# A change to a kernel

A Trainium2 kernel in raw Bass. Each change is traced through the code before it is run; then its result is given, and at the end why.

## The inputs

From the reference program:

~~~python
kernel_name = 'mk_prb_d1_jaxref_r8_367c42'
_drawn_inputs = setup_inputs
def setup_inputs(seed: int=0):
    np.random.seed(seed)
    _w = jnp.asarray
    def _L0_attn_setup():
        import jax, jax.numpy as jnp
        import numpy as np
        EMBED_DIM = 128
        NUM_HEADS = 16
        D_K = EMBED_DIM // NUM_HEADS
        B, T = (4, 256)
        key = jax.random.key(seed)
        k_x, k_wqkv, k_wo = jax.random.split(key, 3)
        x = jax.random.normal(k_x, (B, T, EMBED_DIM), dtype=jnp.float32)
        std = np.sqrt(2.0 / EMBED_DIM).astype(np.float32)
        W_qkv = jax.random.normal(k_wqkv, (EMBED_DIM, 3 * EMBED_DIM), dtype=jnp.float32) * std
        b_qkv = jnp.zeros((3 * EMBED_DIM,), dtype=jnp.float32)
        W_o = jax.random.normal(k_wo, (EMBED_DIM, EMBED_DIM), dtype=jnp.float32) * std
        b_o = jnp.zeros((EMBED_DIM,), dtype=jnp.float32)
        return {'x': x, 'W_qkv': W_qkv, 'b_qkv': b_qkv, 'W_o': W_o, 'b_o': b_o}
    _L0_attn_in = _L0_attn_setup()
    def _L0_ffn_setup():
        import jax, jax.numpy as jnp
        import numpy as np
        B, S, D, F, E, K = (2, 256, 128, 256, 8, 2)
        key = jax.random.key(seed)
        ks = jax.random.split(key, 5)
        scale = 0.02
        return {'x': jax.random.normal(ks[0], (B, S, D), dtype=jnp.float32), 'Wg': jax.random.normal(ks[1], (E, D), dtype=jnp.float32) * scale, 'W1': jax.random.normal(ks[2], (E, F, D), dtype=jnp.float32) * scale, 'W2': jax.random.normal(ks[3], (E, F, D), dtype=jnp.float32) * scale, 'W3': jax.random.normal(ks[4], (E, D, F), dtype=jnp.float32) * scale}
    _L0_ffn_in = _L0_ffn_setup()
    _d = {'L0_attn_x': _L0_attn_in['x'], 'L0_attn_W_qkv': _L0_attn_in['W_qkv'], 'L0_attn_b_qkv': _L0_attn_in['b_qkv'], 'L0_attn_W_o': _L0_attn_in['W_o'], 'L0_attn_b_o': _L0_attn_in['b_o'], 'L0_ffn_Wg': _L0_ffn_in['Wg'], 'L0_ffn_W1': _L0_ffn_in['W1'], 'L0_ffn_W2': _L0_ffn_in['W2'], 'L0_ffn_W3': _L0_ffn_in['W3']}
    _x0 = _d['L0_attn_x']
    _d['L0_attn_x'] = jax.random.normal(jax.random.fold_in(jax.random.key(seed), 1), (4, 512, 128), dtype=_x0.dtype)
    del _x0
    return _d
def setup_inputs(seed=0):
    import zlib
    import numpy as np
    out = dict(_drawn_inputs(seed))
    spreads = {'L0_attn_b_qkv': (0.0, 0.1), 'L0_attn_b_o': (0.0, 0.345)}
    factors = {'L0_ffn_Wg': 8.0, 'L0_ffn_W1': 8.0, 'L0_ffn_W2': 8.0, 'L0_ffn_W3': 8.0}
    for name, (base, spread) in spreads.items():
        noise = np.random.default_rng([zlib.crc32(name.encode()), seed]).standard_normal(out[name].shape)
        drawn = base * np.exp(spread * noise) if base else spread * noise
        out[name] = jnp.asarray(drawn.astype(out[name].dtype))
    for name, factor in factors.items():
        out[name] = (out[name] * factor).astype(out[name].dtype)
    return out
~~~

## The kernel

This version passes the check below. Parts that the changes do not touch are left out, as marked.

~~~python
from contextlib import ExitStack
import concourse.bass as bass
from concourse import mybir
ALU = mybir.AluOpType
ACT = mybir.ActivationFunctionType
AX = mybir.AxisListType
F32 = mybir.dt.float32
BF16 = mybir.dt.bfloat16
I32 = mybir.dt.int32
U32 = mybir.dt.uint32
P = 128
HEADS = 16
DK = 8
QUAD = 4
EXPERTS = 8
# ... lines 16 to 18 left out
Q_PART = (0, 0, 0, 1, 1, 2)
K_PART = (0, 1, 2, 0, 1, 0)
TERM_ROWS = len(Q_PART) * DK
SHIFT_ROW = 64
SHIFT_PARTS = 3
VW = 16
ROWS = 96
CHUNKS = (((0, 0, 0),), ((1, 0, 0),), ((0, 1, 0), (0, 3, 384)), ((1, 1, 0), (1, 3, 384)), ((0, 2, 0), (1, 2, 256)))
DIAGONALS = ((0, 512, 5), (1408, 512, 2), (2304, 512, 1))
MAX_GROUPS = tuple((3, c, 1) for c in range(4)) + tuple((2, c, 1) for c in range(4)) + ((1, 0, 2), (1, 2, 2), (0, 0, 4))
NMAX = len(MAX_GROUPS)
NEXP = 2 * len(CHUNKS)
def chunk_of(c, j):
    for n, parts in enumerate(CHUNKS):
# ... lines 33 to 35 left out
def attention_and_experts(nc, x, w_qkv, b_qkv, bqk_t, w_o, b_o, wg_t, w12_t, w3_t, out):
    B, T, D = x.shape
    F = w12_t.shape[2] // 2
    TILES = T // P
    NT = B * TILES
    QUADS = HEADS // QUAD
    STEPS = B * QUADS
    FC = F // P
    SLOTS = NT * P * TOP
    NBLK = SLOTS // P + EXPERTS - 1
    SCALE = float(DK) ** -0.5
    FIRST_FFN = 4
    assert D == P and T == 512 and HEADS * DK == D and FC == 2
    with ExitStack() as ctx:
        def sb(name, shape, dt=F32):
            return ctx.enter_context(nc.sbuf_tensor(name, shape, dt))
        def bank(name):
            return ctx.enter_context(nc.psum_tensor(name, [P, 512], F32))
        def sem(name):
            return ctx.enter_context(nc.semaphore(name))
        qk_dram = nc.dram_tensor("qk_parts_dram", [B, P, 2, 3, T], BF16).ap()
        xs_dram = nc.dram_tensor("sorted_x_dram", [NBLK * P, D], F32).ap()
        ys_dram = nc.dram_tensor("sorted_y_dram", [NBLK * P, D], F32).ap()
        OTS = QUADS + 1
        wqkv = sb("wqkv", [P, 3 * D])
        wvg = sb("wvg", [P, D + EXPERTS])
        wo = sb("wo", [P, D])
        w12 = sb("w12", [P, EXPERTS, 2 * F])
        w3 = sb("w3", [P, EXPERTS, FC, D])
        bq = sb("bq", [P, 2])
        bv_row = sb("bv_row", [P, D])
        bo_row = sb("bo_row", [P, D])
        ident = sb("ident", [P, P])
        ident_bf = sb("ident_bf", [P, P], BF16)
        ones_bf = sb("ones_bf", [P, P], BF16)
        before = sb("before", [P, P], BF16)
        future = sb("future", [P, P], BF16)
        iota_e = sb("iota_e", [P, EXPERTS])
        iota_128 = sb("iota_128", [P, NT])
        iota_blk = sb("iota_blk", [P, NBLK])
        tri_e = sb("tri_e", [P, EXPERTS, EXPERTS])
        zeros = sb("zeros", [P, 1024])
        ones_rows = sb("ones_rows", [SHIFT_PARTS, QUAD * T], BF16)
        xt = sb("xt", [P, NT, D])
        xn = sb("xn", [P, NT, D])
        xa = sb("xa", [P, NT, D])
        xnT = sb("xnT", [P, B, T])
        stats = sb("stats", [P, NT, 6])
        mv = sb("mv", [P, NT, 2])
# ... lines 85 to 91 stand in the diff
        parts = sb("parts", [P, 2, 2, 3, T], BF16)
        qx = sb("qx", [P, QUADS, QUAD, T], BF16)
        kx = sb("kx", [P, QUADS, QUAD, T], BF16)
        v = sb("v", [P, B, TILES, HEADS, VW])
        nmax = sb("nmax", [P, 2, QUAD, TILES])
        nmr_rows = sb("nmr_rows", [TILES * QUAD, 2, P])
        nm_rest = sb("nm_rest", [TILES * QUAD, 2, P])
        nm_parts = sb("nm_parts", [TILES * QUAD, 2, 3, P], BF16)
        probs = sb("probs", [P, 2, NEXP * 512])
        ot = sb("ot", [P, OTS, T])
        rden = sb("rden", [P, HEADS])
        on = xnT[:, 0, :].rearrange("p (i d) -> p i d", i=TILES)
        onT = xnT[:, 1, :]
        sc = sb("sc", [P, NT, EXPERTS])
        mx = sb("mx", [P, NT, 8])
        ix = sb("ix", [P, NT, 8], U32)
        ixf = sb("ixf", [P, NT, TOP])
        onehot = sb("onehot", [P, NT * TOP, EXPERTS], BF16)
# ... lines 110 to 112 left out
        cnt = sb("cnt", [P, EXPERTS], BF16)
        total = sb("total", [P, EXPERTS])
        over = probs[:, 1, 0:EXPERTS * NT].rearrange("p (e t) -> p e t", t=NT)
        rank = probs[:, 1, 512:512 + NT * TOP * EXPERTS].rearrange("p (n e) -> p n e", e=EXPERTS)
        past = probs[:, 1, 1024:1024 + NBLK * EXPERTS].rearrange("p (n e) -> p n e", e=EXPERTS)
        nblk = sb("nblk", [P, EXPERTS])
        first = sb("first", [P, EXPERTS])
        last = sb("last", [P, EXPERTS])
        first128 = sb("first128", [P, EXPERTS])
# ... lines 122 to 126 left out
        NXS = 4
# ... lines 128 to 131 left out
        yg = w12[:, :, :].rearrange("p e (n d) -> p (e n) d", d=D)
        acc = early[:, 5 * 512:6 * 512].rearrange("p (n d) -> p n d", n=4)
        SM = [bank(f"SM{i}") for i in range(2)]
        ST = [bank(f"ST{i}") for i in range(2)]
        PO = bank("PO")
        M = bank("M")
        FH = bank("FH")
        FM = bank("FM")
        s_x = [sem(f"x_in{b}") for b in range(B)]
        s_w = sem("w_in")
        s_wf = sem("ffn_w_in")
        s_const = sem("const_done")
        s_pc = sem("pool_chain")
        s_zero = sem("zeros_done")
        s_wvg = sem("wvg_done")
# ... lines 147 to 163 stand in the diff
        s_max = sem("max_done")
        s_nm = sem("negmax_parts")
        s_st = sem("scoresT_written")
        s_exp = sem("exp_done")
        s_sel = sem("causal_done")
        s_po = sem("pv_written")
        s_poz = sem("pv_cleared")
# ... lines 171 to 181 left out
        s_fx = sem("ffn_mid_read")
# ... lines 183 to 189 left out
        UNITS = NBLK + 4
# ... lines 191 to 194 left out
        for s in range(STEPS):
            if s + AHEAD < STEPS:
                put(NMAX * s + 10, "shift", s + AHEAD)
            put(NMAX * (s + 1) + 4, "pv", s)
        for b in range(B - 1):
            at = NMAX * (QUADS * (b + 1) + 1)
            for i in range(TILES):
                put(at + 1 + 2 * i, "otT", b, i)
            put(at + 9, "onT", b)
            put(at + 10, "wo", b)
        for n in range(NT * TOP):
            put(1 + n, "scatter", n)
        for u in range(UNITS):
            put(NMAX * (FIRST_FFN + u // 5) + (0, 2, 4, 6, 8)[u % 5], "ffn", u)
        done = NMAX * (FIRST_FFN + UNITS // 5 + 1)
        for t in range(NT):
# ... lines 211 to 218 stand in the diff
        for s in range(STEPS + 3):
            for k in range(NMAX):
                if s + AHEAD < STEPS:
                    order.append(("max1", s + AHEAD, k))
                if s < STEPS and k < NEXP:
                    order.append(("exp1", s, k))
# ... lines 225 to 231 stand in the diff
                    table[w[0]](*w[1:])
# ... lines 233 to 245 stand in the diff
                             zeros[:, 0:m * D]).then_inc(s_xz, 16)
            def bounce(b):
                sp.wait_ge(s_rest, 2 * b + 2)
                sp.dma_start(qk_dram[b], parts[:, b % 2]).then_inc(s_bounce[b], 16)
            def quad_in(s):
                b, g = s // QUADS, s % QUADS
                if s >= QUADS:
                    sp.wait_ge(s_st, NEXP * (s - QUADS + 1))
                if g == 0:
                    sp.wait_ge(s_bounce[b], 16)
                if s >= QUADS:
                    sp.dma_start(qx[SHIFT_ROW:SHIFT_ROW + SHIFT_PARTS, g].rearrange("p c t -> p (c t)"),
                                 zeros[0:SHIFT_PARTS, :].bitcast(BF16)).then_inc(s_slot[g], 16)
                src = qk_dram[b].rearrange("(h d) w a t -> w a d h t", d=DK)
                hs = slice(QUAD * g, QUAD * (g + 1))
                for n in range(len(Q_PART)):
                    rows = slice(DK * n, DK * (n + 1))
                    sp.dma_start(qx[rows, g], src[0, Q_PART[n], :, hs]).then_inc(s_slot[g], 16)
                    sp.dma_start(kx[rows, g], src[1, K_PART[n], :, hs]).then_inc(s_slot[g], 16)
            def shift(s):
                g = s % QUADS
                sp.wait_ge(s_nm, s + 1)
# ... lines 268 to 270 left out
            def block_in(n):
                if n == 0:
                    sp.wait_ge(s_xs_out, 16 * NT * TOP)
                if n >= NXS:
                    sp.wait_ge(s_f1, n - NXS + 1)
                sp.dma_start(xs[:, n % NXS, :], xs_dram[n * P:(n + 1) * P, :]).then_inc(s_xs[n % NXS], 16)
            def ffn(u):
# ... lines 278 to 281 left out
                    block_in(u + NXS - 1)
                if u >= 4:
                    sp.wait_ge(s_fx, u + 1)
                    sp.dma_start(ys_dram[(u - 4) * P:(u - 3) * P, :], fx[:, u % 3, 384:512]).then_inc(s_ys[u % 3], 16)
# ... lines 286 to 291 stand in the diff
                if k == 2 and s >= 1 and s + QUADS - 1 < STEPS:
                    quad_in(s + QUADS - 1)
            def rows_out(b):
                sp.wait_ge(s_res, TILES * (b + 1) if b < B - 1 else TILES * (B - 1) + 1)
                ts = slice(TILES * b, TILES * (b + 1))
                sp.dma_start(out_v[:, ts, :], xt[:, ts, :]).then_inc(s_out, 16)
# ... lines 298 to 304 stand in the diff
        def _(pool):
            n_chain = [0]
            def link(ins):
                n_chain[0] += 1
                ins.then_inc(s_pc, 1)
                pool.wait_ge(s_pc, n_chain[0])
            g = nc.gpsimd
# ... lines 312 to 338 stand in the diff
            g.iota(iota_e[:], [[1, EXPERTS]], base=0, channel_multiplier=0, allow_small_or_imprecise_dtypes=True)
            g.iota(iota_128[:], [[P, NT]], base=0, channel_multiplier=0, allow_small_or_imprecise_dtypes=True)
            g.iota(iota_blk[:], [[1, NBLK]], base=0, channel_multiplier=0, allow_small_or_imprecise_dtypes=True)
            link(g.memset(tri_e[:], 1.0))
            g.affine_select(out=tri_e[:], in_=tri_e[:], compare_op=ALU.is_gt, fill=0.0, base=0,
                            pattern=[[1, EXPERTS], [-1, EXPERTS]], channel_multiplier=0).then_inc(s_const, 1)
            def causal(s, pair):
                pool.wait_ge(s_exp, NEXP * s + 5 * (pair + 1))
                for at, _, n in DIAGONALS:
                    base = 2560 * pair + at - at % 512
                    view = probs[:, s % 2, base:base + 512 * n].rearrange("p (a b) -> p a b", b=512)[:, :, at % 512:at % 512 + P]
                    ins = g.affine_select(out=view, in_=view, compare_op=ALU.is_ge, fill=0.0, base=0,
                                          pattern=[[0, n], [1, P]], channel_multiplier=-1)
                ins.then_inc(s_sel, 1)
# ... lines 353 to 359 stand in the diff
                link(g.tensor_tensor(e, r, q[:, 0, :], ALU.subtract))
                link(g.tensor_scalar(q[:, 1, :], e, 1.0, 0.0, ALU.mult, ALU.add))
                g.tensor_tensor(q[:, 2, :], e, q[:, 1, :], ALU.subtract).then_inc(s_nm, 1)
            def scatter(n):
                if n == 0:
                    pool.wait_ge(s_pos, 1)
                    pool.wait_ge(s_xz, 16 * ((NBLK + 7) // 8))
                    pool.wait_ge(s_xn, B)
                g.indirect_dma_start(out=xs_dram[:, :], out_offset=bass.IndirectOffsetOnAxis(ap=pos[:, n:n + 1], axis=0),
                                     in_=xn[:, n // TOP, :], in_offset=None).then_inc(s_xs_out, 16)
            def exp1(s, k):
                if k % 5 == 4:
                    causal(s, k // 5)
            def gather(t):
                if t == 0:
                    for i in range(3):
                        pool.wait_ge(s_ys[i], 16 * len([u for u in range(4, UNITS) if u % 3 == i]))
                for c in range(TOP):
                    n = TOP * t + c
# ... lines 379 to 385 stand in the diff
            act.dma_start(wqkv[:, :], w_qkv).then_inc(s_w, 16)
            act.dma_start(bq[:, :], bqk_t).then_inc(s_w, 16)
            act.dma_start(wvg[:, D:D + EXPERTS], wg_t).then_inc(s_w, 16)
# ... lines 389 to 414 stand in the diff
                if s >= 2 and k == 0:
                    act.wait_ge(s_po, s - 1)
                a.activation(probs[:, s % 2, 512 * k:512 * (k + 1)], ST[n % 2][:, :], ACT.Exp).then_inc(s_exp, 1)
# ... lines 418 to 424 stand in the diff
                    act.wait_ge(s_rest, 2 * B)
                act.wait_ge(s_f1, u + 1)
                if u >= 7:
                    act.wait_ge(s_ys[u % 3], 16 * len(range(4 + (u - 4) % 3, u, 3)))
                a.copy(fx[:, u % 3, :], FM[:, :]).then_inc(s_fx, 1)
                if 1 <= u <= NBLK:
                    act.wait_ge(s_fh, u)
                    if u >= 2:
                        act.wait_ge(s_hid, u - 1)
                    a.activation(th[:, :], FH[:, 0:F], ACT.Tanh, scale=0.5).then_inc(s_th, 1)
            def route():
# ... lines 436 to 444 stand in the diff
            n_chain = [0]
            def link(ins):
                n_chain[0] += 1
                ins.then_inc(s_dc, 1)
                dve.wait_ge(s_dc, n_chain[0])
            e.memset(zeros[:], 0.0).then_inc(s_zero, 1)
            e.memset(ones_rows[:], 1.0).then_inc(s_zero, 1)
            def layer_norm(b):
                ts = slice(TILES * b, TILES * (b + 1))
                dve.wait_ge(s_x[b], 16)
                for t in range(TILES * b, TILES * (b + 1)):
                    ins = e.bn_stats(stats[:, t, :], xt[:, t, :])
                link(ins)
                for t in range(TILES * b, TILES * (b + 1)):
                    ins = e.bn_aggr(mv[:, t, :], stats[:, t, :])
                link(ins)
# ... lines 461 to 522 stand in the diff
                                            in1=xa[:, t, :], op0=ALU.mult, op1=ALU.add))
                last_batch = t >= NT - TILES
                e.scalar_tensor_tensor(out=(xa if last_batch else xt)[:, t, :], in0=yg[:, TOP * t + 1, :],
                                       scalar=prob[:, 1, t:t + 1], in1=acc[:, t % 4, :], op0=ALU.mult,
                                       op1=ALU.add).then_inc(s_acc if last_batch else s_res, 1)
            def ffn(u):
                if 1 <= u <= NBLK:
                    n = u - 1
                    dve.wait_ge(s_th, u)
                    link(e.scalar_tensor_tensor(out=th[:, :], in0=th[:, :], scalar=1.0, in1=FH[:, 0:F],
                                                op0=ALU.add, op1=ALU.mult))
                    if n >= 3:
                        dve.wait_ge(s_f1, n + 1)
                    e.scalar_tensor_tensor(out=hid[:, n % 3, :], in0=th[:, :], scalar=0.5, in1=FH[:, F:2 * F],
# ... lines 537 to 543 stand in the diff
                link(ins)
                e.tensor_tensor(dsc[:, :], mx[:, :, 1], mx[:, :, 0], ALU.subtract).then_inc(s_ds, 1)
                for t in range(NT):
                    ins = e.max_index(ix[:, t, :], mx[:, t, :], sc[:, t, :])
                link(ins)
                link(e.tensor_copy(ixf[:, :, :], ix[:, :, 0:TOP]))
                oh = onehot[:, :, :]
                e.tensor_tensor(oh, ixf[:, :, :].rearrange("p t k -> p (t k)")[:, :, None].to_broadcast([P, NT * TOP, EXPERTS]),
                                iota_e[:, None, :].to_broadcast([P, NT * TOP, EXPERTS]), ALU.is_equal).then_inc(s_oh, 1)
                dve.wait_ge(s_oh, 1)
                with nc.allow_low_precision(reason="counts up to 32 are exact"):
                    e.tensor_reduce(cnt[:, :], oh.rearrange("p n e -> p e n"), AX.X, ALU.add).then_inc(s_oh, 1)
                dve.wait_ge(s_es, 1)
                link(e.tensor_scalar(dsc[:, :], esc[:, :], 1.0, None, ALU.add))
                link(e.reciprocal(prob[:, 0, :], dsc[:, :]))
                e.tensor_tensor(prob[:, 1, :], prob[:, 0, :], esc[:, :], ALU.mult)
                dve.wait_ge(s_rank, 1)
                link(e.tensor_copy(total[:, :], FH[:, NT * TOP * EXPERTS:NT * TOP * EXPERTS + EXPERTS]))
                link(e.tensor_tensor(over[:, :, :], total[:, :, None].to_broadcast([P, EXPERTS, NT]),
                                     iota_128[:, None, :].to_broadcast([P, EXPERTS, NT]), ALU.is_gt))
                link(e.tensor_reduce(nblk[:, :], over[:, :, :], AX.X, ALU.add))
                link(e.tensor_tensor(tri_t[:, :, :], tri_e[:, :, :], nblk[:, None, :].to_broadcast([P, EXPERTS, EXPERTS]), ALU.mult))
                link(e.tensor_reduce(first[:, :], tri_t[:, :, :], AX.X, ALU.add))
                e.tensor_tensor(last[:, :], first[:, :], nblk[:, :], ALU.add)
                link(e.tensor_scalar(first128[:, :], first[:, :], float(P), None, ALU.mult))
                link(e.tensor_tensor(rank[:, :, :], FH[:, 0:NT * TOP * EXPERTS].rearrange("p (n e) -> p n e", e=EXPERTS),
                                     first128[:, None, :].to_broadcast([P, NT * TOP, EXPERTS]), ALU.add))
                link(e.tensor_tensor(rank[:, :, :], rank[:, :, :], oh, ALU.mult))
                link(e.tensor_reduce(posf[:, :], rank[:, :, :], AX.X, ALU.add))
                e.tensor_copy(pos[:, :], posf[:, :]).then_inc(s_pos, 1)
                link(e.tensor_tensor(past[:, :, :], iota_blk[:, :, None].to_broadcast([P, NBLK, EXPERTS]),
                                     last[:, None, :].to_broadcast([P, NBLK, EXPERTS]), ALU.is_ge))
                link(e.tensor_reduce(ebf[:, :], past[:, :, :], AX.X, ALU.add))
                e.tensor_scalar(eb[:, :], ebf[:, :], float(EXPERTS - 1), None, ALU.min).then_inc(s_eb, 1)
            in_order({"ln": layer_norm, "combine": combine, "q": q_read, "k": k_read, "v": v_read, "max1": max1, "shift": shift, "otT": otT, "wo": wo_read,
                      "ffn": ffn, "route": route})
        @block.tensor
# ... lines 581 to 620 stand in the diff
                    pe.wait_ge(s_max, n - 1)
                i, c0, heads = MAX_GROUPS[k]
                w = P * (i + 1)
                bank = SM[n % 2]
                for c in range(heads):
                    t_.matmul(bank[:, w * c:w * (c + 1)], qx[0:ROWS, g, c0 + c, P * i:P * (i + 1)],
                              kx[0:ROWS, g, c0 + c, 0:w], start=(c == 0), stop=False, skip_group_check=True)
                for c in range(heads):
                    at = w * c + P * i
                    ins = t_.matmul(bank[:, at:at + P], ident_bf[:, :], future[:, :], start=False, stop=(c == heads - 1),
# ... lines 631 to 640 stand in the diff
                if k == 0:
                    pe.wait_ge(s_shift[g], 48 * (s // QUADS + 1))
                if n >= 2:
                    pe.wait_ge(s_exp, n - 1)
                for m, (c, j, at) in enumerate(CHUNKS[k % 5]):
                    h = 2 * (k // 5) + c
                    w = T - P * j
                    ins = t_.matmul(ST[n % 2][:, at:at + w], kx[0:ROWS, g, h, P * j:P * (j + 1)],
                                    qx[0:ROWS, g, h, P * j:T], start=(m == 0), stop=True, skip_group_check=True)
                ins.then_inc(s_st, 1)
            def pv(s):
                b, g = s // QUADS, s % QUADS
                pe.wait_ge(s_sel, 2 * (s + 1))
                if s >= 1:
                    pe.wait_ge(s_ot, s)
                if g == 0:
# ... lines 657 to 663 stand in the diff
                        n, at = chunk_of(c, j)
                        o = 512 * n + at
                        ins = t_.matmul(PO[32 * c:32 * c + VW, P * j:T], v[:, b, j, QUAD * g + c, :],
# ... lines 667 to 689 stand in the diff
                for d in range(1, N):
                    t_.matmul(FH[:, d * EXPERTS:N * EXPERTS], ones_bf[:, :], oh[:, 0:(N - d) * EXPERTS],
                              start=False, stop=(d == N - 1), skip_group_check=True)
                t_.matmul(FH[:, N * EXPERTS:(N + 1) * EXPERTS], ones_bf[:, :], cnt[:, :],
                          start=False, stop=True, skip_group_check=True).then_inc(s_rank, 1)
# ... lines 695 to 700 stand in the diff
                    pe.wait_ge(s_fx, u)
                src = xs[:, u % NXS, :]
                if u < NBLK:
                    pe.wait_ge(s_xs[u % NXS], 16 * (u // NXS + 1))
                    ins = t_.transpose(FM[:, 0:P], src, ident[:, :])
                if 3 <= u < NBLK + 3:
                    pe.wait_ge(s_hid, u - 2)
                    h = hid[:, u % 3, :]
                    for c in range(FC):
                        ins = t_.transpose(FM[:, P * (c + 1):P * (c + 2)], h[:, P * c:P * (c + 1)], ident[:, :])
                elif u < 3:
                    for c in range(FC):
                        ins = t_.transpose(FM[:, P * (c + 1):P * (c + 2)], src, ident[:, :])
                if u >= 4:
                    e3 = expert.pop(u - 4)
                    for c in range(FC):
                        ins = t_.matmul(FM[:, 384:512], fx[:, (u - 1) % 3, P * (c + 1):P * (c + 2)],
                                        w3[:, bass.ds(e3, 1), c, :], start=(c == 0), stop=(c == FC - 1), skip_group_check=True)
                else:
                    ins = t_.transpose(FM[:, 384:512], src, ident[:, :])
                ins.then_inc(s_f1, 1)
# ... lines 722 to 731 left out
def kernel(**inputs):
# ... lines 733 to 737 left out
    E, F, D = a['L0_ffn_W1'].shape
# ... lines 739 to 758 left out
~~~

## The check

Each version is built for the chip and then run in the instruction-level simulator with its race detector on. The run must end, and the outputs must be finite and agree with the reference within bounds. A version can fail by a data race, a semaphore race, a deadlock, NaN or inf, wrong values, a read of memory that it has not written, or a refusal by the build. The simulator fills memory that was never written with NaN and refuses most reads of bytes that still belong to an earlier tile.

## Change 1, to the kernel above

~~~diff
--- before.py
+++ after.py
@@ -85,7 +85,6 @@
         ve = sb("ve", [P, NT])
         sd = sb("sd", [P, NT])
         rstd = sb("rstd", [P, NT])
-        nmr = sb("nmr", [P, NT])
         early = sb("early", [P, 6 * T])
         qkf = early[:, 0:4 * T].rearrange("p (n w t) -> p n w t", n=2, w=2)
         rest = early[:, 4 * T:6 * T].rearrange("p (w t) -> p w t", w=2)
@@ -147,17 +146,14 @@
         s_dc = sem("dve_chain")
         s_ve = sem("var_done")
         s_sd = sem("sd_done")
-        s_rstd = sem("rstd_done")
         s_xn = sem("xn_done")
         s_acc = sem("last_batch_experts_added")
-        s_m = sem("misc_written")
-        s_mf = sem("misc_read")
         s_part = sem("parts_done")
         s_rest = sem("rest_done")
         s_bounce = [sem(f"parts_in_dram{b}") for b in range(B)]
         s_slot = [sem(f"qkx_in{g}") for g in range(QUADS)]
         s_shift = [sem(f"shift_in{g}") for g in range(QUADS)]
-        s_fill = [sem(f"qkx_filled{g}") for g in range(QUADS)]
+        s_fill = sem("qkx_filled")
         s_v = sem("v_done")
         s_v1 = sem("v_ones_done")
         s_sm = sem("scores_written")
@@ -211,8 +207,13 @@
             put(done + 2 * t, "gather", t)
             put(done + 2 * t + 5, "combine", t)
         order = []
-        for b in range(B):
-            order += [("ln", b), ("xnT", b), ("q", b), ("k", b), ("v", b, 0), ("v", b, 1)]
+        order += [("ln", 0), ("xnT", 0), ("q", 0), ("k", 0), ("part", 0, 0), ("ln", 1), ("rest", 0, 0), ("part", 0, 1), ("xnT", 1),
+                  ("rest", 0, 1), ("bounce", 0), ("v", 0, 0), ("v", 0, 1)]
+        for b in range(1, B):
+            order += [("q", b), ("k", b), ("part", b, 0), ("rest", b, 0)]
+            if b + 1 < B:
+                order += [("ln", b + 1), ("xnT", b + 1)]
+            order += [("part", b, 1), ("rest", b, 1), ("bounce", b), ("v", b, 0), ("v", b, 1)]
         order.append(("route",))
         for s in range(AHEAD):
             order += [("max1", s, k) for k in range(NMAX)] + [("shift", s)]
@@ -225,7 +226,23 @@
                 order += beside[s, k]
         order += [("otT", B - 1, i) for i in range(TILES)] + [("onT", B - 1), ("wo", B - 1)]
         MISC = ("xnT", "q", "k", "v", "shift", "otT", "onT", "wo")
-        turn = {w: n for n, w in enumerate([w for w in order if w[0] in MISC])}
+        SPREAD = (M, PO, FM, FH)
+        bank_of, turn, uses = {}, {}, {}
+        misc = [w for w in order if w[0] in MISC]
+        for n, w in enumerate(misc):
+            early_work = w[0] in ("xnT", "q", "k", "v")
+            at_end = w[0] in ("otT", "onT", "wo") and w[1] == B - 1
+            home = SPREAD[n % 4] if early_work else (M, *SM, ST[0], ST[1], FM)[n % 6] if at_end else M
+            bank_of[w] = home
+            turn[w] = uses.get(home.name, 0)
+            uses[home.name] = turn[w] + 1
+        before_steps = {b.name: sum(1 for w in misc if w[0] in ("xnT", "q", "k", "v") and bank_of[w] is b) for b in SPREAD}
+        s_m = {b.name: sem(f"written_{b.name}") for b in (*SPREAD, *SM, *ST)}
+        s_mf = {b.name: sem(f"read_{b.name}") for b in (*SPREAD, *SM, *ST)}
+        def written(*w):
+            return s_m[bank_of[w].name], turn[w] + 1
+        def read(*w):
+            return s_mf[bank_of[w].name], turn[w] + 1
         def in_order(table):
             for w in order:
                 if w[0] in table:
@@ -233,13 +250,22 @@
         x_v = x.rearrange("b (t p) d -> p b t d", p=P)
         out_v = out.rearrange("b (t p) d -> p (b t) d", p=P)
         block = ctx.enter_context(nc.Block())
+        def split_rest(eng, e, b, n):
+            eng.wait_ge(s_part, 2 * b + n + 1)
+            if n == 0:
+                if b:
+                    eng.wait_ge(s_rest, 2 * b)
+                e.tensor_tensor(rest[:, :, :], qkf[:, b % 2], parts[:, b % 2, :, 0, :], ALU.subtract).then_inc(s_rest, 1)
+            else:
+                e.tensor_tensor(parts[:, b % 2, :, 2, :], rest[:, :, :], parts[:, b % 2, :, 1, :],
+                                ALU.subtract).then_inc(s_rest, 1)
         @block.sync
         def _(sp):
             for b in range(B):
                 sp.dma_start(xt[:, TILES * b:TILES * (b + 1), :], x_v[:, b]).then_inc(s_x[b], 16)
             sp.dma_start(w12[:, :, :], w12_t).then_inc(s_wf, 16)
             sp.dma_start(w3[:, :, :, :], w3_t).then_inc(s_wf, 16)
-            sp.wait_ge(s_zero, 1)
+            sp.wait_ge(s_zero, 2)
             for n in range(0, NBLK, 8):
                 m = min(8, NBLK - n)
                 sp.dma_start(xs_dram[n * P:(n + m) * P, :].rearrange("(p r) d -> p (r d)", p=P),
@@ -286,6 +312,14 @@
             def parts_out(b):
                 bounce(b)
                 if b == 0:
+                    zero_bf = zeros[:, None, :].bitcast(BF16)
+                    for rows, dst, src in ((slice(TERM_ROWS, ROWS), qx, zero_bf), (slice(TERM_ROWS, SHIFT_ROW), kx, zero_bf),
+                                           (slice(SHIFT_ROW + SHIFT_PARTS, ROWS), kx, zero_bf)):
+                        n = rows.stop - rows.start
+                        sp.dma_start(dst[rows].rearrange("p g c t -> p g (c t)"),
+                                     src[rows].to_broadcast([n, QUADS, QUAD * T])).then_inc(s_fill, 16)
+                    sp.dma_start(kx[SHIFT_ROW:SHIFT_ROW + SHIFT_PARTS].rearrange("p g c t -> p g (c t)"),
+                                 ones_rows[:, None, :].to_broadcast([SHIFT_PARTS, QUADS, QUAD * T])).then_inc(s_fill, 16)
                     for s in range(QUADS):
                         quad_in(s)
             def exp1(s, k):
@@ -298,7 +332,7 @@
             def combine(t):
                 if t % TILES == TILES - 1 and t < NT - TILES:
                     rows_out(t // TILES)
-            in_order({"k": parts_out, "shift": shift, "exp1": exp1, "ffn": ffn, "combine": combine})
+            in_order({"bounce": parts_out, "shift": shift, "exp1": exp1, "ffn": ffn, "combine": combine})
             rows_out(B - 1)
             sp.wait_ge(s_out, 16 * B)
         @block.gpsimd
@@ -312,27 +346,14 @@
             link(g.memset(ident[:], 0.0))
             g.affine_select(out=ident[:], in_=ident[:], compare_op=ALU.not_equal, fill=1.0, base=0,
                             pattern=[[-1, P]], channel_multiplier=1).then_inc(s_const, 1)
-            def normalize(b):
-                pool.wait_ge(s_x[b], 16)
-                pool.wait_ge(s_rstd, b + 1)
-                for t in range(TILES * b, TILES * (b + 1)):
-                    ins = g.tensor_scalar(xn[:, t, :], xt[:, t, :], rstd[:, t:t + 1], nmr[:, t:t + 1], ALU.mult, ALU.add)
-                ins.then_inc(s_xn, 1)
             pool.wait_ge(s_const, 1)
             g.tensor_copy(ident_bf[:], ident[:]).then_inc(s_const, 1)
             link(g.memset(future[:], 0.0))
             g.affine_select(out=future[:], in_=future[:], compare_op=ALU.is_ge, fill=MASKED, base=0,
                             pattern=[[-1, P]], channel_multiplier=1).then_inc(s_const, 1)
-            def rest_of(b):
-                pool.wait_ge(s_part, 2 * b + 1)
+            def rest_of(b, n):
                 if b:
-                    pool.wait_ge(s_rest, 2 * b)
-                g.tensor_tensor(rest[:, :, :], qkf[:, b % 2], parts[:, b % 2, :, 0, :], ALU.subtract).then_inc(s_rest, 1)
-                pool.wait_ge(s_part, 2 * b + 2)
-                g.tensor_tensor(parts[:, b % 2, :, 2, :], rest[:, :, :], parts[:, b % 2, :, 1, :],
-                                ALU.subtract).then_inc(s_rest, 1)
-            g.memset(v[:].rearrange("p a b c d -> p (a b c) d")[:, :, DK + 1:VW], 0.0)
-            g.memset(v[:].rearrange("p a b c d -> p (a b c) d")[:, :, DK:DK + 1], 1.0).then_inc(s_v1, 1)
+                    split_rest(pool, g, b, n)
             link(g.memset(before[:], 1.0))
             g.affine_select(out=before[:], in_=before[:], compare_op=ALU.is_gt, fill=0.0, base=0,
                             pattern=[[1, P]], channel_multiplier=-1).then_inc(s_const, 1)
@@ -353,7 +374,7 @@
             def shift(s):
                 r, q = nmr_rows[:, s % 2, :], nm_parts[:, s % 2]
                 e = nm_rest[:, s % 2, :]
-                pool.wait_ge(s_mf, turn["shift", s] + 1)
+                pool.wait_ge(*read("shift", s))
                 if s >= 2:
                     pool.wait_ge(s_shift[s % QUADS - 2 if s % QUADS >= 2 else s % QUADS + 2], 48 * ((s - 2) // QUADS + 1))
                 link(g.tensor_scalar(q[:, 0, :], r, 1.0, 0.0, ALU.mult, ALU.add))
@@ -379,7 +400,7 @@
                     g.indirect_dma_start(out=yg[:, n, :], out_offset=None, in_=ys_dram[:, :],
                                          in_offset=bass.IndirectOffsetOnAxis(ap=pos[:, n:n + 1], axis=0)
                                          ).then_inc(s_yg[t], 16)
-            in_order({"ln": normalize, "exp1": exp1, "shift": shift, "k": rest_of, "scatter": scatter, "gather": gather})
+            in_order({"exp1": exp1, "shift": shift, "rest": rest_of, "scatter": scatter, "gather": gather})
         @block.scalar
         def _(act):
             a = nc.scalar
@@ -389,26 +410,23 @@
             act.dma_start(bv_row[:, :], b_qkv[2 * D:3 * D].rearrange("(a d) -> a d", a=1).to_broadcast([P, D])).then_inc(s_w, 16)
             act.dma_start(bo_row[:, :], b_o.rearrange("(a d) -> a d", a=1).to_broadcast([P, D])).then_inc(s_w, 16)
             act.dma_start(wo[:, :], w_o).then_inc(s_w, 16)
-            act.wait_ge(s_zero, 2)
-            zero_bf = zeros[:, :].bitcast(BF16)
-            for g in range(QUADS):
-                act.dma_start(qx[TERM_ROWS:ROWS, g], zero_bf[TERM_ROWS:ROWS, :]).then_inc(s_fill[g], 16)
-                act.dma_start(kx[TERM_ROWS:SHIFT_ROW, g], zero_bf[TERM_ROWS:SHIFT_ROW, :]).then_inc(s_fill[g], 16)
-                act.dma_start(kx[SHIFT_ROW + SHIFT_PARTS:ROWS, g], zero_bf[SHIFT_ROW + SHIFT_PARTS:ROWS, :]).then_inc(s_fill[g], 16)
-                act.dma_start(kx[SHIFT_ROW:SHIFT_ROW + SHIFT_PARTS, g], ones_rows[:, :]).then_inc(s_fill[g], 16)
             def root(b):
                 act.wait_ge(s_ve, b + 1)
                 a.activation(sd[:, TILES * b:TILES * (b + 1)], ve[:, TILES * b:TILES * (b + 1)], ACT.Sqrt).then_inc(s_sd, 1)
             def xnT_read(b):
-                act.wait_ge(s_m, turn["xnT", b] + 1)
-                a.copy(xnT[:, b, :], M[:, :]).then_inc(s_mf, 1)
-            def k_parts(b):
-                act.wait_ge(s_mf, turn["k", b] + 1)
-                if b >= 2:
-                    act.wait_ge(s_bounce[b - 2], 16)
-                a.copy(parts[:, b % 2, :, 0, :], qkf[:, b % 2]).then_inc(s_part, 1)
-                act.wait_ge(s_rest, 2 * b + 1)
-                a.copy(parts[:, b % 2, :, 1, :], rest[:, :, :]).then_inc(s_part, 1)
+                act.wait_ge(*written("xnT", b))
+                home = bank_of["xnT", b]
+                a.copy(xnT[:, b, :], home[:, :]).then_inc(s_mf[home.name], 1)
+            def part(b, n):
+                if n == 0:
+                    act.wait_ge(*read("q", b))
+                    act.wait_ge(*read("k", b))
+                    if b >= 2:
+                        act.wait_ge(s_bounce[b - 2], 16)
+                    a.copy(parts[:, b % 2, :, 0, :], qkf[:, b % 2]).then_inc(s_part, 1)
+                else:
+                    act.wait_ge(s_rest, 2 * b + 1)
+                    a.copy(parts[:, b % 2, :, 1, :], rest[:, :, :]).then_inc(s_part, 1)
             def exp1(s, k):
                 n = NEXP * s + k
                 act.wait_ge(s_st, n + 1)
@@ -418,7 +436,7 @@
             def pv(s):
                 act.wait_ge(s_po, s + 1)
                 if s >= OTS:
-                    act.wait_ge(s_m, turn["otT", (s - OTS) // QUADS, TILES - 1] + 1)
+                    act.wait_ge(*written("otT", (s - OTS) // QUADS, TILES - 1))
                 a.copy(ot[:, s % OTS, :], PO[:, :]).then_inc(s_ot, 1)
             def ffn(u):
                 if u == 0:
@@ -436,9 +454,10 @@
                 act.wait_ge(s_ds, 1)
                 a.activation(esc[:, :], dsc[:, :], ACT.Exp).then_inc(s_es, 1)
             def onT_read(b):
-                act.wait_ge(s_m, turn["onT", b] + 1)
-                a.copy(onT[:, :], M[:, :]).then_inc(s_mf, 1)
-            in_order({"ln": root, "xnT": xnT_read, "k": k_parts, "exp1": exp1, "pv": pv, "ffn": ffn, "route": route, "onT": onT_read})
+                act.wait_ge(*written("onT", b))
+                home = bank_of["onT", b]
+                a.copy(onT[:, :], home[:, :]).then_inc(s_mf[home.name], 1)
+            in_order({"ln": root, "xnT": xnT_read, "part": part, "exp1": exp1, "pv": pv, "ffn": ffn, "route": route, "onT": onT_read})
         @block.vector
         def _(dve):
             e = nc.vector
@@ -461,62 +480,68 @@
                 e.tensor_scalar(ve[:, ts], mv[:, ts, 1], EPS, None, ALU.add).then_inc(s_ve, 1)
                 dve.wait_ge(s_sd, b + 1)
                 link(e.reciprocal(rstd[:, ts], sd[:, ts]))
-                e.scalar_tensor_tensor(out=nmr[:, ts], in0=mv[:, ts, 0], scalar=-1.0, in1=rstd[:, ts],
-                                       op0=ALU.mult, op1=ALU.mult).then_inc(s_rstd, 1)
+                for t in range(TILES * b, TILES * (b + 1)):
+                    ins = e.tensor_scalar(xn[:, t, :], xt[:, t, :], mv[:, t, 0:1], rstd[:, t:t + 1], ALU.subtract, ALU.mult)
+                ins.then_inc(s_xn, 1)
                 if b == 0:
                     dve.wait_ge(s_w, 16 * 6)
                     e.tensor_copy(wvg[:, 0:D], wqkv[:, 2 * D:3 * D]).then_inc(s_wvg, 1)
                     e.memset(ones_bf[:], 1.0)
                     e.memset(PO[:, :], 0.0).then_inc(s_poz, 1)
             def q_read(b):
-                dve.wait_ge(s_m, turn["q", b] + 1)
+                dve.wait_ge(*written("q", b))
                 if b >= 2:
                     dve.wait_ge(s_rest, 2 * b - 3)
-                e.tensor_scalar(qkf[:, b % 2, 0, :], M[:, :], bq[:, 0:1], SCALE, ALU.add, ALU.mult).then_inc(s_mf, 1)
+                home = bank_of["q", b]
+                e.tensor_scalar(qkf[:, b % 2, 0, :], home[:, :], bq[:, 0:1], SCALE, ALU.add, ALU.mult).then_inc(s_mf[home.name], 1)
             def k_read(b):
-                dve.wait_ge(s_m, turn["k", b] + 1)
-                e.tensor_scalar(qkf[:, b % 2, 1, :], M[:, :], bq[:, 1:2], None, ALU.add).then_inc(s_mf, 1)
+                dve.wait_ge(*written("k", b))
+                home = bank_of["k", b]
+                e.tensor_scalar(qkf[:, b % 2, 1, :], home[:, :], bq[:, 1:2], None, ALU.add).then_inc(s_mf[home.name], 1)
             def v_read(b, half):
-                dve.wait_ge(s_m, turn["v", b, half] + 1)
-                m = M[:, :].rearrange("p (t c) -> p t c", t=2)
+                dve.wait_ge(*written("v", b, half))
+                home = bank_of["v", b, half]
+                m = home[:, :].rearrange("p (t c) -> p t c", t=2)
                 for i in range(2):
                     t = 2 * half + i
                     e.tensor_tensor(v[:, b, t, :, 0:DK], m[:, i, 0:D].rearrange("p (h d) -> p h d", d=DK),
                                     bv_row[:, :].rearrange("p (h d) -> p h d", d=DK), ALU.add).then_inc(s_v, 1)
                 t = TILES * b + 2 * half
-                e.tensor_copy(sc[:, t:t + 2, :], m[:, :, D:D + EXPERTS]).then_inc(s_mf, 1)
+                e.tensor_copy(sc[:, t:t + 2, :], m[:, :, D:D + EXPERTS]).then_inc(s_mf[home.name], 1)
             def max1(s, k):
                 n = NMAX * s + k
                 i, c, heads = MAX_GROUPS[k]
                 dve.wait_ge(s_sm, n + 1)
                 if k == 0 and s >= 2:
-                    dve.wait_ge(s_m, turn["shift", s - 2] + 1)
+                    dve.wait_ge(*written("shift", s - 2))
                 w = P * (i + 1)
                 e.tensor_reduce(nmax[:, s % 2, c:c + heads, i], SM[n % 2][:, 0:heads * w].rearrange("p (c w) -> p c w", w=w),
                                 AX.X, ALU.max, negate=True).then_inc(s_max, 1)
             def shift(s):
-                dve.wait_ge(s_m, turn["shift", s] + 1)
+                dve.wait_ge(*written("shift", s))
                 if s >= 2:
                     dve.wait_ge(s_nm, s - 1)
-                e.tensor_copy(nmr_rows[:, s % 2, :], M[0:TILES * QUAD, 0:P]).then_inc(s_mf, 1)
+                e.tensor_copy(nmr_rows[:, s % 2, :], M[0:TILES * QUAD, 0:P]).then_inc(s_mf[M.name], 1)
             def otT(b, i):
-                dve.wait_ge(s_m, turn["otT", b, i] + 1)
-                m = M[:, :].rearrange("p (h r) -> p h r", r=32)
+                dve.wait_ge(*written("otT", b, i))
+                home = bank_of["otT", b, i]
+                m = home[:, :].rearrange("p (h r) -> p h r", r=32)
                 link(e.reciprocal(rden[:, :], m[:, :, DK]))
                 if b:
-                    dve.wait_ge(s_m, turn["onT", b - 1] + 1)
+                    dve.wait_ge(*written("onT", b - 1))
                 e.tensor_tensor(on[:, i, :].rearrange("p (h d) -> p h d", d=DK), m[:, :, 0:DK],
-                                rden[:, :, None].to_broadcast([P, HEADS, DK]), ALU.mult).then_inc(s_mf, 1)
+                                rden[:, :, None].to_broadcast([P, HEADS, DK]), ALU.mult).then_inc(s_mf[home.name], 1)
             def wo_read(b):
-                dve.wait_ge(s_m, turn["wo", b] + 1)
+                dve.wait_ge(*written("wo", b))
                 ts = slice(TILES * b, TILES * (b + 1))
-                m = M[:, :].rearrange("p (t d) -> p t d", d=D)
+                home = bank_of["wo", b]
+                m = home[:, :].rearrange("p (t d) -> p t d", d=D)
                 if b == B - 1:
                     dve.wait_ge(s_res, NT - TILES)
                     dve.wait_ge(s_acc, TILES)
                     e.tensor_tensor(xt[:, ts, :], m, xa[:, ts, :], ALU.add).then_inc(s_res, 1)
                 else:
-                    e.tensor_tensor(xa[:, ts, :], m, xa[:, ts, :], ALU.add).then_inc(s_mf, 1)
+                    e.tensor_tensor(xa[:, ts, :], m, xa[:, ts, :], ALU.add).then_inc(s_mf[home.name], 1)
             def combine(t):
                 dve.wait_ge(s_yg[t], 16 * TOP)
                 link(e.scalar_tensor_tensor(out=acc[:, t % 4, :], in0=yg[:, TOP * t, :], scalar=prob[:, 0, t:t + 1],
@@ -537,7 +562,8 @@
                                            op0=ALU.mult, op1=ALU.mult).then_inc(s_hid, 1)
             def route():
                 dve.wait_ge(s_const, 5)
-                dve.wait_ge(s_mf, turn["v", B - 1, 1] + 1)
+                for half in range(2):
+                    dve.wait_ge(*read("v", B - 1, half))
                 e.tensor_tensor(xa[:, :, :], xt[:, :, :], bo_row[:, None, :].to_broadcast([P, NT, D]), ALU.add)
                 for t in range(NT):
                     ins = e.max(mx[:, t, :], sc[:, t, :])
@@ -581,40 +607,50 @@
         def _(pe):
             t_ = nc.tensor
             def my_turn(*w):
+                home = bank_of[w]
                 if turn[w] > 0:
-                    pe.wait_ge(s_mf, turn[w])
+                    pe.wait_ge(s_mf[home.name], turn[w])
+                if w[0] in ("otT", "onT", "wo") and w[1] == B - 1:
+                    pe.wait_ge(s_max, NMAX * STEPS)
+                    pe.wait_ge(s_exp, NEXP * STEPS)
+                    pe.wait_ge(s_fx, UNITS)
+                return home
+            def free_of_early_work(home):
+                pe.wait_ge(s_mf[home.name], before_steps[home.name])
             def xnT_(b):
-                my_turn("xnT", b)
+                home = my_turn("xnT", b)
                 if b == 0:
                     pe.wait_ge(s_const, 1)
                 pe.wait_ge(s_xn, b + 1)
                 for i in range(TILES):
-                    ins = t_.transpose(M[:, P * i:P * (i + 1)], xn[:, TILES * b + i, :], ident[:, :])
-                ins.then_inc(s_m, 1)
+                    ins = t_.transpose(home[:, P * i:P * (i + 1)], xn[:, TILES * b + i, :], ident[:, :])
+                ins.then_inc(s_m[home.name], 1)
             def q_(b):
-                my_turn("q", b)
+                home = my_turn("q", b)
+                pe.wait_ge(*read("xnT", b))
                 if b == 0:
                     pe.wait_ge(s_w, 16 * 6)
-                t_.matmul(M[:, :], wqkv[:, 0:D], xnT[:, b, :], start=True, stop=True).then_inc(s_m, 1)
+                    pe.wait_ge(s_poz, 1)
+                t_.matmul(home[:, :], wqkv[:, 0:D], xnT[:, b, :], start=True, stop=True).then_inc(s_m[home.name], 1)
             def k_(b):
-                my_turn("k", b)
-                t_.matmul(M[:, :], wqkv[:, D:2 * D], xnT[:, b, :], start=True, stop=True).then_inc(s_m, 1)
+                home = my_turn("k", b)
+                t_.matmul(home[:, :], wqkv[:, D:2 * D], xnT[:, b, :], start=True, stop=True).then_inc(s_m[home.name], 1)
             def v_(b, half):
-                my_turn("v", b, half)
+                home = my_turn("v", b, half)
                 if b == 0:
                     pe.wait_ge(s_wvg, 1)
                 for i in range(2):
                     t = 2 * half + i
-                    ins = t_.matmul(M[:, 256 * i:256 * i + D + EXPERTS], xnT[:, b, P * t:P * (t + 1)], wvg[:, :],
+                    ins = t_.matmul(home[:, 256 * i:256 * i + D + EXPERTS], xnT[:, b, P * t:P * (t + 1)], wvg[:, :],
                                     start=True, stop=True)
-                ins.then_inc(s_m, 1)
+                ins.then_inc(s_m[home.name], 1)
             def max1(s, k):
                 n = NMAX * s + k
                 g = s % QUADS
                 if k == 0:
                     pe.wait_ge(s_slot[g], (16 * 12 if s < QUADS else 16 * 12 + 16 * 13 * (s // QUADS)))
-                if k == 0 and s < QUADS:
-                    pe.wait_ge(s_fill[g], 64)
+                if n == 0:
+                    pe.wait_ge(s_fill, 64)
                 if n == 0:
                     pe.wait_ge(s_const, 3)
                 if n >= 2:
@@ -631,10 +667,10 @@
                                     skip_group_check=True)
                 ins.then_inc(s_sm, 1)
             def shift(s):
-                my_turn("shift", s)
+                home = my_turn("shift", s)
                 pe.wait_ge(s_max, NMAX * (s + 1))
-                t_.transpose(M[0:TILES * QUAD, 0:P], nmax[:, s % 2, :, :].rearrange("p c i -> p (c i)"),
-                             ident[:, :]).then_inc(s_m, 1)
+                t_.transpose(home[0:TILES * QUAD, 0:P], nmax[:, s % 2, :, :].rearrange("p c i -> p (c i)"),
+                             ident[:, :]).then_inc(s_m[home.name], 1)
             def exp1(s, k):
                 n = NEXP * s + k
                 g = s % QUADS
@@ -657,7 +693,7 @@
                     pe.wait_ge(s_v, TILES * (b + 1))
                 if s == 0:
                     pe.wait_ge(s_v1, 1)
-                    pe.wait_ge(s_poz, 1)
+                    free_of_early_work(PO)
                 for j in range(TILES):
                     w = T - P * j
                     for c in range(QUAD):
@@ -667,23 +703,27 @@
                                         probs[:, s % 2, o:o + w], start=(j == 0), stop=(j == TILES - 1))
                 ins.then_inc(s_po, 1)
             def otT(b, i):
-                my_turn("otT", b, i)
+                home = my_turn("otT", b, i)
                 pe.wait_ge(s_ot, QUADS * (b + 1))
                 for g in range(QUADS):
-                    ins = t_.transpose(M[:, P * g:P * (g + 1)], ot[:, (QUADS * b + g) % OTS, P * i:P * (i + 1)], ident[:, :])
-                ins.then_inc(s_m, 1)
+                    ins = t_.transpose(home[:, P * g:P * (g + 1)], ot[:, (QUADS * b + g) % OTS, P * i:P * (i + 1)], ident[:, :])
+                ins.then_inc(s_m[home.name], 1)
             def onT_(b):
-                my_turn("onT", b)
+                home = my_turn("onT", b)
                 for i in range(TILES):
-                    ins = t_.transpose(M[:, P * i:P * (i + 1)], on[:, i, :], ident[:, :])
-                ins.then_inc(s_m, 1)
+                    pe.wait_ge(*read("otT", b, i))
+                for i in range(TILES):
+                    ins = t_.transpose(home[:, P * i:P * (i + 1)], on[:, i, :], ident[:, :])
+                ins.then_inc(s_m[home.name], 1)
             def wo_(b):
-                my_turn("wo", b)
+                home = my_turn("wo", b)
+                pe.wait_ge(*read("onT", b))
                 for i in range(TILES):
-                    ins = t_.matmul(M[:, D * i:D * (i + 1)], onT[:, P * i:P * (i + 1)], wo[:, :], start=True, stop=True)
-                ins.then_inc(s_m, 1)
+                    ins = t_.matmul(home[:, D * i:D * (i + 1)], onT[:, P * i:P * (i + 1)], wo[:, :], start=True, stop=True)
+                ins.then_inc(s_m[home.name], 1)
             def route():
                 pe.wait_ge(s_oh, 2)
+                free_of_early_work(FH)
                 N = NT * TOP
                 oh = onehot[:, :, :].rearrange("p n e -> p (n e)")
                 t_.matmul(FH[:, 0:N * EXPERTS], before[:, :], oh, start=True, stop=False, skip_group_check=True)
@@ -695,6 +735,7 @@
             expert = {}
             def ffn(u):
                 if u == 0:
+                    free_of_early_work(FM)
                     pe.wait_ge(s_eb, 1)
                     pe.wait_ge(s_wf, 32)
                 if u >= 1:
~~~

### Trace

1. Hunks in order.
- `nmr` tile is removed.
- `s_rstd`, `s_m`, `s_mf` are removed as single semaphores; `s_fill` becomes one semaphore.
- `order` is rewritten with new entries `part`, `rest`, `bounce`; `ln` of the next batch moves earlier.
- `bank_of`, `turn` and per-bank `s_m`/`s_mf` spread early work over M, PO, FM, FH and the tail over M, SM, ST, FM.
- `split_rest` is defined; SP waits `s_zero` 2.
- `parts_out` fills `qx`/`kx` constants; it is keyed on `bounce`.
- Pool loses `normalize` and both memsets of `v`; `rest_of(b, n)` acts only `if b`.
- Pool's shift wait and table change.
- ACT loses its fill DMAs; `k_parts` becomes `part(b, n)`; the other reads use `home`.
- DVE does the normalisation itself; its readers use `home`; `route` waits for both v halves.
- PE uses `home`, adds `s_poz` before q of batch 0, and adds `free_of_early_work`.

2. Bank assignment, first trips. The order among MISC entries is xnT0, q0, k0, xnT1, v00, v01, q1, k1. With `SPREAD[n % 4]` this gives M, PO, FM, FH, M, PO, FM, FH, with turn 0 for the first four and turn 1 for the next four. Each `my_turn` waits `s_mf[home.name]` to reach `turn`, so v00 on M waits for one read of M, which is `xnT_read(0)` on ACT. PO gets a DVE memset before q0; q0 on PE waits `pe.wait_ge(s_poz, 1)`. No bank is shared without a wait in this stretch.

3. Layer norm on DVE. `link(e.reciprocal(rstd[:, ts], sd[:, ts]))` finishes `rstd`; `mv` was linked after `bn_aggr`. The new `tensor_scalar` reads `xt`, `mv[:, t, 0:1]` and `rstd[:, t:t + 1]`, two [P, 1] scalars of one dtype, in SBUF. `s_xn` rises by 1 per batch on the last of four in-order instructions, and PE waits `s_xn` at b + 1. The scatter on Pool still waits `s_xn` B. Legal and ordered.

4. Fill DMAs. Four DMAs each add 16 to `s_fill`, total 64, and PE waits 64 at n == 0. The sources are `zeros`, 1024 fp32 read as 2048 bf16, and `ones_rows` of width QUAD*T = 2048. SP earlier waits `s_zero` 2, and DVE raises it once for each memset. Shapes agree: 48, 16 and 29 rows for the three zero fills, 3 for the ones.

5. Who now does the subtraction for batch 0? Trace `s_rest`. Its increments are the two `.then_inc(s_rest, 1)` inside `split_rest`. The calls of `split_rest` in the changed code amount to one: Pool's

`def rest_of(b, n):` / `if b:` / `split_rest(pool, g, b, n)`.

For ("rest", 0, 0) and ("rest", 0, 1) Pool issues nothing. The helper takes an engine argument and has a branch `if b:` for its own wait, which suggests a second caller for batch 0. Is there one on DVE? The DVE table reads `in_order({"ln": layer_norm, "combine": combine, "q": q_read, "k": k_read, "v": v_read, "max1": max1, "shift": shift, "otT": otT, "wo": wo_read, "ffn": ffn, "route": route})`; it is not altered and has no "rest". The ACT table has "part" and no "rest". The SP table has "bounce" and no "rest". The left-out lines, PE's table among them, are not changed by the diff, while `split_rest` is a name the diff creates, so no unseen line can call it. All lines of the DVE block, printed or in the diff, are accounted for.

6. Run ACT by hand. root(0) waits `s_ve` 1 and completes. `xnT_read(0)` waits for `written` of M and copies. part(0, 0) waits the reads of q0 and k0 on PO and FM, which DVE delivers, and copies `qkf[:, 0]`, so `s_part` = 1. root(1) follows and completes. part(0, 1) then executes `act.wait_ge(s_rest, 2 * b + 1)`, that is `s_rest` >= 1, with `s_rest` at 0. The batch 0 increment does not exist, and the first that does is Pool's for b = 1.

7. Can Pool's batch 1 increment release it? split_rest(b=1, n=0) first waits `s_part` at `2 * b + n + 1` = 3, and then `s_rest` at 2. `s_part` stands at 1 and needs ACT past part(0, 1) and through part(1, 0). ACT waits on `s_rest`, and Pool waits on `s_part`: a closed circle.

8. What the others do meanwhile. PE writes xnT1 into FH; the copy `xnT_read(1)` lies behind part(0, 1) on ACT, so `pe.wait_ge(*read("xnT", b))` for q1 never passes. DVE reaches q_read(1) and waits for q1. SP stops in bounce(0) at `sp.wait_ge(s_rest, 2 * b + 2)`, that is 2. Every engine is stopped, on every schedule, since each queue issues in its own order.

9. Second place: the ones column of `v`. The removed pair held `.then_inc(s_v1, 1)`, and no added line increments `s_v1`. PE still has `pe.wait_ge(s_v1, 1)` in pv at s == 0, so that wait could not be met either. `v[..., DK:VW]` would also have no visible writer, but the wait precedes any read of it.

10. Anything met earlier that could fail otherwise? Before the stop, DVE writes `qkf[:, 0]`, ACT copies it after both read counts, and DVE v_read(0) reads M and PO after `written`. Pool's constants keep their links, and `s_const` still reaches 5. The semaphore count grows by about a dozen, small against the 256 on the core, of which some are reserved. No unordered pair shows in this prefix, and the build has no visible operand rule broken.

11. Weighing. Batch 0's residual has no producer (steps 5 to 7), and `s_v1` has no increment (step 9). The first is met early and on every schedule; the second would stop the run later. The forecast is a hang: ACT at `s_rest` >= 1, Pool at `s_part` >= 3, with PE, DVE and SP behind them.

Verdict before the run: it deadlocks (chance of passing: 2 in 100).

### Result

The version deadlocked.

~~~text
DeadlockException: Deadlock detected!
simulate(): machine quiescent with 27 timeline(s) still parked — deadlock:
  core 0 I-1046: parked on SemWait { wait: SyncWait { sync_type: semaphore, id: 116, ant_name: Some("rest_done"), wait_mode: sem_ge_imm, wait_value: Some(1), wait_reg: None }, receive_overhead_ns: 8 }
  core 0 I-1759: parked on SemWait { wait: SyncWait { sync_type: semaphore, id: 181, ant_name: Some("written_FM"), wait_mode: sem_ge_imm, wait_value: Some(2), wait_reg: None }, receive_overhead_ns: 7 }
[cut]
~~~

## Trying a fix

Steps 5 to 7 found this: the printed `rest_done` wait for 1 is ACT's in `part(0, 1)`; `written_FM` at 2 is DVE's `q_read(1)`. The list is cut. DVE needs batch 0's calls; step 9's memsets and `s_v1` increment must return too.

~~~diff
--- before.py
+++ after.py
@@ -355,4 +355,6 @@
                 if b:
                     split_rest(pool, g, b, n)
+            g.memset(v[:].rearrange("p a b c d -> p (a b c) d")[:, :, DK + 1:VW], 0.0)
+            g.memset(v[:].rearrange("p a b c d -> p (a b c) d")[:, :, DK:DK + 1], 1.0).then_inc(s_v1, 1)
             link(g.memset(before[:], 1.0))
             g.affine_select(out=before[:], in_=before[:], compare_op=ALU.is_gt, fill=0.0, base=0,
@@ -602,5 +604,8 @@
                 link(e.tensor_reduce(ebf[:, :], past[:, :, :], AX.X, ALU.add))
                 e.tensor_scalar(eb[:, :], ebf[:, :], float(EXPERTS - 1), None, ALU.min).then_inc(s_eb, 1)
-            in_order({"ln": layer_norm, "combine": combine, "q": q_read, "k": k_read, "v": v_read, "max1": max1, "shift": shift, "otT": otT, "wo": wo_read,
+            def rest_of(b, n):
+                if b == 0:
+                    split_rest(dve, e, b, n)
+            in_order({"ln": layer_norm, "combine": combine, "q": q_read, "k": k_read, "v": v_read, "max1": max1, "shift": shift, "otT": otT, "wo": wo_read, "rest": rest_of,
                       "ffn": ffn, "route": route})
         @block.tensor
~~~

DVE raises `s_rest` to 1 and 2 after `s_part` reaches 1 and 2, so ACT and SP proceed; Pool waits for `s_rest` 2 before batch 1, which orders the two engines' increments. The restored memsets give `s_v1` its increment and touch columns of `v` that `v_read` does not write. The main risk is a second fault in the bank rotation that the early hang hid; the printed counts show none. Chance of passing: 85 in 100.

The patched version failed with a data race.

~~~text
RaceCondition: Single-core race (core 0)
WRITE(rden) without proper synchronization with prior op READ(rden) which is DVE instruction #480, but this WRITE is only synchronized with DVE instructions through #479.
Prior Instruction I-2650 : DVE TensorTensor wait:S[written_M]>=37 out=[dt.float32@xnT_set:[[2048, 128], [1, 128]]] in=[dt.float32@M_set:[[512, 128], [32, 16], [1, 8]], dt.float32@rden_set:[[16, 128], [1, 16], [0, 8]]] op=AluOpType.mult  update:S[read_M]++1
Current Instruction I-2652 : DVE Reciprocal wait:S[written_SM0]>=1 out=[dt.float32@rden_set:[[16, 128], [1, 16]]] in=[dt.float32@SM0_set+8:[[512, 128], [32, 16]]]  update:S[dve_chain]++1
~~~

### A second try, on top of the first

The first fault is gone: the simulator got to the last batch, and another line of the change now shows. `written_M` at 37 is the multiply's wait for `onT` of the batch before, so I-2650 is `otT(B - 1, 0)`; I-2652, waiting for `written_SM0` at 1, is the reciprocal of `otT(B - 1, 1)`. Both use the one `rden`. On the single bank M, PE waited for the previous multiply's `s_mf` before its next transposes, so the next reciprocal came after that read. The change gave these tiles separate banks at the end: SM0's wait carries nothing about the multiply on M, and DVE is synchronized only through #479. The reciprocal needs the previous multiply's completion. Waiting there serves all four tiles and leaves the spread banks.

~~~diff
--- before.py
+++ after.py
@@ -529,4 +529,6 @@
                 home = bank_of["otT", b, i]
                 m = home[:, :].rearrange("p (h r) -> p h r", r=32)
+                if i:
+                    dve.wait_ge(*read("otT", b, i - 1))
                 link(e.reciprocal(rden[:, :], m[:, :, DK]))
                 if b:
~~~

The wait names the bank and count that the previous `otT` multiply raises, so the overwrite of `rden` follows its read. That multiply precedes the wait in DVE's queue, so no cycle arises. Tile 0 keeps the M chain behind it. The tiles of `on` are disjoint, and PE waits for all four before `onT`; `wo` waits for `onT`'s read. A further fault in the last few instructions or wrong values remain possible, but no printed line shows one. Chance of passing: 88 in 100.

The patched version passed the check.

The run confirms that no fault remains that the check sees; a chip was not tried. The patch cures: the added wait supplies the order `rden` lacked in the last batch. In earlier batches M already gave that order. The memset hunk was not run alone. The first try's "the printed counts show none" overlooked `otT`, whose printed lines share `rden` across banks.

## Why change 1 failed

The deciding rule comes from the code: a wait needs an increment that is issued. In the passing kernel Pool's `rest_of(b)` ran for every batch and Pool wrote `v`'s ones column. The second rule, from the race detector: program order between compute instructions on one engine does not free a buffer for overwriting; the overwrite must be ordered after the earlier read's completion, by a wait or an explicit drain of its own or through a chain of other waits. The single bank M supplied it before. A chip would hang too at the first fault; the Trainium skill's page on debugging hangs names unsatisfiable semaphore waits as a cause.

The trace in hindsight. The forecast was right by the real cause. Steps 5 to 7 decided it: one caller, `if b:`, and `s_rest` at 0 against 1. Step 8's DVE wait at q1 fits the second printed wait.

One number in step 10 is loose: "grows by about a dozen". Sixteen per-bank semaphores are added, and three singles plus three of `s_fill` go, so the net is ten.

Step 9's second fault is true in the code but was not reached by the failing version; the patched version restores the memsets and the increment. Step 5 excluded left-out lines by the newness of `split_rest`, a sound inference.

The trace followed the banks through their first trips and did not follow the last batch, where spreading `otT` over several banks left the shared `rden` without its order. The hang hid that race until the first try removed it.

To carry over. When a change moves work into a helper that different engines call for different batches, list for each batch which engine's table really calls it, and match every wait on its semaphore to an issued increment. Do the same for a semaphore whose only increment sat in a removed block, as with `s_v1`. When work that shared one bank is spread over several, ask which other buffers, such as `rden`, that bank's turn had been ordering.
